# Expert-block input loads issued from the ScalarE queue, and one slot lookup shared by the first two expert matmuls

A Trainium2 kernel in raw Bass, reviewed for correctness before it was run.

## The reference

~~~python
import numpy as np
import jax
import jax.numpy as jnp
def _softmax(x, axis=-1):
    return jax.nn.softmax(x, axis=axis)
def _gelu(x):
    return jax.nn.gelu(x, approximate=True)
def _silu(x):
    return jax.nn.silu(x)
def _sigmoid(x):
    return jax.nn.sigmoid(x)
def _layernorm(x, axis=-1, eps=1e-05):
    m = jnp.mean(x, axis=axis, keepdims=True)
    v = jnp.var(x, axis=axis, keepdims=True)
    return (x - m) / jnp.sqrt(v + eps)
def _scatter_add(tgt, idx, src, axis=0):
    return tgt.at[idx].add(src)
def _segment_sum(src, seg, n):
    return jax.ops.segment_sum(src, seg, n)
kernel_name = 'mk_early_fusion_d1_tok_img768_r4_8e5db4'
def setup_inputs(seed: int=0):
    np.random.seed(seed)
    _w = jnp.asarray
    def _rec_inputs():
        import jax
        import jax.numpy as jnp
        _rk = jax.random.key(seed)
        x = -0.000596345 + 1.00056 * jax.random.normal(jax.random.fold_in(_rk, 1), (2, 3, 64, 64), jnp.float32)
        txt = -0.000190561 + 0.886117 * jax.random.normal(jax.random.fold_in(_rk, 2), (2, 32, 192), jnp.float32)
        return (x, txt)
    x, txt = _rec_inputs()
    def _L0_tok_setup():
        import jax, jax.numpy as jnp
        import numpy as np
        B = 16
        IMG = 64
        CH = 3
        EMBED = 64
        GP = 16
        PRE = [1, 2, 4]
        N_LEVELS = 3
        FUSED = EMBED * N_LEVELS
        def hilbert_flat_indices(n):
            t = np.arange(n * n, dtype=np.int64)
            x = np.zeros(n * n, dtype=np.int64)
            y = np.zeros(n * n, dtype=np.int64)
            s = 1
            while s < n:
                rx = 1 & t // 2
                ry = 1 & (t ^ rx)
                swap = ry == 0
                flip = swap & (rx == 1)
                x = np.where(flip, s - 1 - x, x)
                y = np.where(flip, s - 1 - y, y)
                x2 = np.where(swap, y, x)
                y2 = np.where(swap, x, y)
                x, y = (x2, y2)
                x = x + s * rx
                y = y + s * ry
                t = t // 4
                s *= 2
            return y * n + x
        def _level(x, idx, W, b, p, gp):
            Bsz, C, H, _ = x.shape
            h = H // p
            t = x.reshape(Bsz, C, h, p, h, p).transpose(0, 2, 4, 3, 5, 1).reshape(Bsz, h * h, p * p * C)
            t = t[:, idx]
            t = t.reshape(Bsz, h * h // gp, gp * p * p * C)
            return t @ W.T + b
        def _interp_linear(x, n_out):
            L = x.shape[1]
            pos = (jnp.arange(n_out, dtype=jnp.float32) + 0.5) * (L / n_out) - 0.5
            pos = jnp.clip(pos, 0.0, L - 1)
            i0 = jnp.floor(pos).astype(jnp.int32)
            i1 = jnp.minimum(i0 + 1, L - 1)
            w = (pos - i0).astype(x.dtype)
            return x[:, i0] * (1.0 - w)[None, :, None] + x[:, i1] * w[None, :, None]
        key = jax.random.key(seed)
        ks = jax.random.split(key, 9)
        inp = {'x': jax.random.normal(ks[0], (B, CH, IMG, IMG), jnp.float32)}
        for i, p in enumerate(PRE):
            din = CH * p * p * GP
            inp[f'W{i}'] = jax.random.normal(ks[1 + 2 * i], (EMBED, din), jnp.float32) * din ** (-0.5)
            inp[f'b{i}'] = jax.random.normal(ks[2 + 2 * i], (EMBED,), jnp.float32) * 0.02
        inp['Wf'] = jax.random.normal(ks[7], (FUSED, FUSED), jnp.float32) * FUSED ** (-0.5)
        inp['bf'] = jax.random.normal(ks[8], (FUSED,), jnp.float32) * 0.02
        for i, p in enumerate(PRE):
            inp[f'idx{i}'] = jnp.asarray(hilbert_flat_indices(IMG // p), jnp.int32)
        return inp
    _L0_tok_all = _L0_tok_setup()
    _L0_tok_in = {k: v for k, v in _L0_tok_all.items() if k in ('W0', 'b0', 'W1', 'b1', 'W2', 'b2', 'Wf', 'bf', 'idx0', 'idx1', 'idx2')}
    del _L0_tok_all
    def _L0_attn_setup():
        import jax, jax.numpy as jnp
        import numpy as np
        DIM = 192
        NUM_HEADS = 12
        HEAD_DIM = DIM // NUM_HEADS
        HIDDEN = int(DIM * 4.0)
        EPS = 1e-08
        def layer_norm(x, w, b):
            mu = jnp.mean(x, axis=-1, keepdims=True)
            var = jnp.mean(jnp.square(x - mu), axis=-1, keepdims=True)
            return (x - mu) * jax.lax.rsqrt(var + EPS) * w + b
        def linear_attention(x, qkv_w, qkv_b, proj_w, proj_b):
            B, N, C = x.shape
            qkv = (x @ qkv_w + qkv_b).reshape(B, N, 3, NUM_HEADS, HEAD_DIM)
            qkv = qkv.transpose(2, 0, 3, 1, 4)
            q, k, v = (qkv[0], qkv[1], qkv[2])
            q = jax.nn.elu(q) + 1.0
            k = jax.nn.elu(k) + 1.0
            kv = jnp.einsum('bhsd,bhse->bhde', k, v)
            z = 1.0 / jnp.einsum('bhsd,bhd->bhs', q, k.sum(axis=-2))
            out = jnp.einsum('bhde,bhsd,bhs->bhse', kv, q, z)
            out = out.transpose(0, 2, 1, 3).reshape(B, N, C)
            return out @ proj_w + proj_b
        key = jax.random.key(seed)
        ks = jax.random.split(key, 10)
        s = 0.02
        return {'x': jax.random.normal(ks[0], (16, 1024, DIM), dtype=jnp.float32), 'qkv_w': jax.random.normal(ks[1], (DIM, 3 * DIM), dtype=jnp.float32) * s, 'qkv_b': jnp.zeros((3 * DIM,), dtype=jnp.float32), 'proj_w': jax.random.normal(ks[2], (DIM, DIM), dtype=jnp.float32) * s, 'proj_b': jnp.zeros((DIM,), dtype=jnp.float32), 'fc1_w': jax.random.normal(ks[3], (DIM, HIDDEN), dtype=jnp.float32) * s, 'fc1_b': jnp.zeros((HIDDEN,), dtype=jnp.float32), 'fc2_w': jax.random.normal(ks[4], (HIDDEN, DIM), dtype=jnp.float32) * s, 'fc2_b': jnp.zeros((DIM,), dtype=jnp.float32), 'ln1_w': jnp.ones((DIM,), dtype=jnp.float32), 'ln1_b': jnp.zeros((DIM,), dtype=jnp.float32), 'ln2_w': jnp.ones((DIM,), dtype=jnp.float32), 'ln2_b': jnp.zeros((DIM,), dtype=jnp.float32)}
    _L0_attn_all = _L0_attn_setup()
    _L0_attn_in = {k: v for k, v in _L0_attn_all.items() if k in ('qkv_w', 'qkv_b', 'proj_w', 'proj_b', 'fc1_w', 'fc1_b', 'fc2_w', 'fc2_b', 'ln1_w', 'ln1_b', 'ln2_w', 'ln2_b')}
    del _L0_attn_all
    def _L0_ffn_setup():
        import jax, jax.numpy as jnp
        import numpy as np
        E, TOPK = (32, 2)
        D, HID, BOT, OUT = (192, 512, 64, 192)
        B, S = (2, 128)
        key = jax.random.key(seed)
        ks = jax.random.split(key, 7)
        p = lambda k, shape: jax.random.normal(k, shape, dtype=jnp.float32) * 0.02
        return {'x': jax.random.normal(ks[0], (B, S, D), dtype=jnp.float32), 'gate_w': p(ks[1], (E, D)), 'W1': p(ks[2], (E, D, HID)), 'b1': jnp.zeros((E, HID), jnp.float32), 'W2': p(ks[3], (E, HID, HID)), 'b2': jnp.zeros((E, HID), jnp.float32), 'W3': p(ks[4], (E, HID, BOT)), 'b3': jnp.zeros((E, BOT), jnp.float32), 'Wl': p(ks[5], (E, BOT, OUT)), 'bl': jnp.zeros((E, OUT), jnp.float32)}
    _L0_ffn_all = _L0_ffn_setup()
    _L0_ffn_in = {k: v for k, v in _L0_ffn_all.items() if k in ('gate_w', 'W1', 'b1', 'W2', 'b2', 'W3', 'b3', 'Wl', 'bl')}
    del _L0_ffn_all
    return {'x': x, 'txt': txt, 'L0_tok_W0': _L0_tok_in['W0'], 'L0_tok_b0': _L0_tok_in['b0'], 'L0_tok_W1': _L0_tok_in['W1'], 'L0_tok_b1': _L0_tok_in['b1'], 'L0_tok_W2': _L0_tok_in['W2'], 'L0_tok_b2': _L0_tok_in['b2'], 'L0_tok_Wf': _L0_tok_in['Wf'], 'L0_tok_bf': _L0_tok_in['bf'], 'L0_tok_idx0': _L0_tok_in['idx0'], 'L0_tok_idx1': _L0_tok_in['idx1'], 'L0_tok_idx2': _L0_tok_in['idx2'], 'L0_attn_qkv_w': _L0_attn_in['qkv_w'], 'L0_attn_qkv_b': _L0_attn_in['qkv_b'], 'L0_attn_proj_w': _L0_attn_in['proj_w'], 'L0_attn_proj_b': _L0_attn_in['proj_b'], 'L0_attn_fc1_w': _L0_attn_in['fc1_w'], 'L0_attn_fc1_b': _L0_attn_in['fc1_b'], 'L0_attn_fc2_w': _L0_attn_in['fc2_w'], 'L0_attn_fc2_b': _L0_attn_in['fc2_b'], 'L0_attn_ln1_w': _L0_attn_in['ln1_w'], 'L0_attn_ln1_b': _L0_attn_in['ln1_b'], 'L0_attn_ln2_w': _L0_attn_in['ln2_w'], 'L0_attn_ln2_b': _L0_attn_in['ln2_b'], 'L0_ffn_gate_w': _L0_ffn_in['gate_w'], 'L0_ffn_W1': _L0_ffn_in['W1'], 'L0_ffn_b1': _L0_ffn_in['b1'], 'L0_ffn_W2': _L0_ffn_in['W2'], 'L0_ffn_b2': _L0_ffn_in['b2'], 'L0_ffn_W3': _L0_ffn_in['W3'], 'L0_ffn_b3': _L0_ffn_in['b3'], 'L0_ffn_Wl': _L0_ffn_in['Wl'], 'L0_ffn_bl': _L0_ffn_in['bl']}
def reference(x, txt, L0_tok_W0, L0_tok_b0, L0_tok_W1, L0_tok_b1, L0_tok_W2, L0_tok_b2, L0_tok_Wf, L0_tok_bf, L0_tok_idx0, L0_tok_idx1, L0_tok_idx2, L0_attn_qkv_w, L0_attn_qkv_b, L0_attn_proj_w, L0_attn_proj_b, L0_attn_fc1_w, L0_attn_fc1_b, L0_attn_fc2_w, L0_attn_fc2_b, L0_attn_ln1_w, L0_attn_ln1_b, L0_attn_ln2_w, L0_attn_ln2_b, L0_ffn_gate_w, L0_ffn_W1, L0_ffn_b1, L0_ffn_W2, L0_ffn_b2, L0_ffn_W3, L0_ffn_b3, L0_ffn_Wl, L0_ffn_bl):
    import jax
    import jax.numpy as jnp
    def _L0_tok_ref(x, W0, b0, W1, b1, W2, b2, Wf, bf, idx0, idx1, idx2):
        import jax, jax.numpy as jnp
        import numpy as np
        B = 16
        IMG = 64
        CH = 3
        EMBED = 64
        GP = 16
        PRE = [1, 2, 4]
        N_LEVELS = 3
        FUSED = EMBED * N_LEVELS
        def hilbert_flat_indices(n):
            t = np.arange(n * n, dtype=np.int64)
            x = np.zeros(n * n, dtype=np.int64)
            y = np.zeros(n * n, dtype=np.int64)
            s = 1
            while s < n:
                rx = 1 & t // 2
                ry = 1 & (t ^ rx)
                swap = ry == 0
                flip = swap & (rx == 1)
                x = np.where(flip, s - 1 - x, x)
                y = np.where(flip, s - 1 - y, y)
                x2 = np.where(swap, y, x)
                y2 = np.where(swap, x, y)
                x, y = (x2, y2)
                x = x + s * rx
                y = y + s * ry
                t = t // 4
                s *= 2
            return y * n + x
        def _level(x, idx, W, b, p, gp):
            Bsz, C, H, _ = x.shape
            h = H // p
            t = x.reshape(Bsz, C, h, p, h, p).transpose(0, 2, 4, 3, 5, 1).reshape(Bsz, h * h, p * p * C)
            t = t[:, idx]
            t = t.reshape(Bsz, h * h // gp, gp * p * p * C)
            return t @ W.T + b
        def _interp_linear(x, n_out):
            L = x.shape[1]
            pos = (jnp.arange(n_out, dtype=jnp.float32) + 0.5) * (L / n_out) - 0.5
            pos = jnp.clip(pos, 0.0, L - 1)
            i0 = jnp.floor(pos).astype(jnp.int32)
            i1 = jnp.minimum(i0 + 1, L - 1)
            w = (pos - i0).astype(x.dtype)
            return x[:, i0] * (1.0 - w)[None, :, None] + x[:, i1] * w[None, :, None]
        Ws = [(idx0, W0, b0, PRE[0]), (idx1, W1, b1, PRE[1]), (idx2, W2, b2, PRE[2])]
        outs = [_level(x, idx, W, b, p, GP) for idx, W, b, p in Ws]
        n_tokens = outs[0].shape[1]
        outs = [outs[0]] + [_interp_linear(o, n_tokens) for o in outs[1:]]
        y = jnp.concatenate(outs, axis=-1)
        return y @ Wf.T + bf
    def _L0_attn_ref(x, qkv_w, qkv_b, proj_w, proj_b, fc1_w, fc1_b, fc2_w, fc2_b, ln1_w, ln1_b, ln2_w, ln2_b):
        import jax, jax.numpy as jnp
        import numpy as np
        DIM = 192
        NUM_HEADS = 12
        HEAD_DIM = DIM // NUM_HEADS
        HIDDEN = int(DIM * 4.0)
        EPS = 1e-08
        def layer_norm(x, w, b):
            mu = jnp.mean(x, axis=-1, keepdims=True)
            var = jnp.mean(jnp.square(x - mu), axis=-1, keepdims=True)
            return (x - mu) * jax.lax.rsqrt(var + EPS) * w + b
        def linear_attention(x, qkv_w, qkv_b, proj_w, proj_b):
            B, N, C = x.shape
            qkv = (x @ qkv_w + qkv_b).reshape(B, N, 3, NUM_HEADS, HEAD_DIM)
            qkv = qkv.transpose(2, 0, 3, 1, 4)
            q, k, v = (qkv[0], qkv[1], qkv[2])
            q = jax.nn.elu(q) + 1.0
            k = jax.nn.elu(k) + 1.0
            kv = jnp.einsum('bhsd,bhse->bhde', k, v)
            z = 1.0 / jnp.einsum('bhsd,bhd->bhs', q, k.sum(axis=-2))
            out = jnp.einsum('bhde,bhsd,bhs->bhse', kv, q, z)
            out = out.transpose(0, 2, 1, 3).reshape(B, N, C)
            return out @ proj_w + proj_b
        y = linear_attention(layer_norm(x, ln1_w, ln1_b), qkv_w, qkv_b, proj_w, proj_b)
        x = x + y
        h = layer_norm(x, ln2_w, ln2_b)
        h = jax.nn.gelu(h @ fc1_w + fc1_b, approximate=False) @ fc2_w + fc2_b
        return x + h
    def _L0_ffn_ref(x, gate_w, W1, b1, W2, b2, W3, b3, Wl, bl):
        import jax, jax.numpy as jnp
        import numpy as np
        E, TOPK = (32, 2)
        D, HID, BOT, OUT = (192, 512, 64, 192)
        B, S = (2, 128)
        Bz, Sl, d = x.shape
        xt = x.reshape(-1, d)
        scores = jax.nn.softmax(xt @ gate_w.T, axis=-1)
        topk_w, topk_idx = jax.lax.top_k(scores, TOPK)
        topk_w = topk_w / (topk_w.sum(-1, keepdims=True) + 1e-20)
        gelu = lambda v: jax.nn.gelu(v, approximate=False)
        h = gelu(jnp.einsum('nd,edh->enh', xt, W1) + b1[:, None, :])
        h = gelu(jnp.einsum('enh,ehg->eng', h, W2) + b2[:, None, :])
        z = jnp.einsum('eng,egb->enb', h, W3) + b3[:, None, :]
        out_all = jnp.einsum('enb,ebo->eno', z, Wl) + bl[:, None, :]
        sel = jnp.take_along_axis(out_all.transpose(1, 0, 2), topk_idx[:, :, None], axis=1)
        y = (sel * topk_w[:, :, None]).sum(axis=1)
        return y.reshape(Bz, Sl, OUT)
    h = _L0_tok_ref(x, L0_tok_W0, L0_tok_b0, L0_tok_W1, L0_tok_b1, L0_tok_W2, L0_tok_b2, L0_tok_Wf, L0_tok_bf, L0_tok_idx0, L0_tok_idx1, L0_tok_idx2)
    h = jnp.concatenate([h, txt], axis=1)
    h = h + _L0_attn_ref(_layernorm(h, axis=-1), L0_attn_qkv_w, L0_attn_qkv_b, L0_attn_proj_w, L0_attn_proj_b, L0_attn_fc1_w, L0_attn_fc1_b, L0_attn_fc2_w, L0_attn_fc2_b, L0_attn_ln1_w, L0_attn_ln1_b, L0_attn_ln2_w, L0_attn_ln2_b)
    h = h + _L0_ffn_ref(_layernorm(h, axis=-1), L0_ffn_gate_w, L0_ffn_W1, L0_ffn_b1, L0_ffn_W2, L0_ffn_b2, L0_ffn_W3, L0_ffn_b3, L0_ffn_Wl, L0_ffn_bl)
    return h
_drawn_inputs = setup_inputs
def setup_inputs(seed=0):
    import zlib
    import numpy as np
    out = dict(_drawn_inputs(seed))
    spreads = {'L0_attn_qkv_b': (0.0, 0.468),
     'L0_attn_proj_b': (0.0, 0.1),
     'L0_attn_fc1_b': (0.0, 0.47),
     'L0_attn_fc2_b': (0.0, 0.1),
     'L0_attn_ln1_w': (1.0, 0.6),
     'L0_attn_ln1_b': (0.0, 0.8),
     'L0_attn_ln2_w': (1.0, 0.6),
     'L0_attn_ln2_b': (0.0, 0.8),
     'L0_ffn_b1': (0.0, 0.8),
     'L0_ffn_b2': (0.0, 0.8),
     'L0_ffn_b3': (0.0, 0.8),
     'L0_ffn_bl': (0.0, 0.8)}
    factors = {'L0_tok_b0': 4.508,
     'L0_tok_b1': 4.547,
     'L0_tok_b2': 4.082,
     'L0_attn_qkv_w': 6.664,
     'L0_attn_proj_w': 3.2,
     'L0_ffn_W1': 8.0,
     'L0_ffn_W2': 8.0,
     'L0_ffn_W3': 8.0,
     'L0_ffn_Wl': 8.0}
    for name, (base, spread) in spreads.items():
        noise = np.random.default_rng([zlib.crc32(name.encode()), seed]).standard_normal(out[name].shape)
        drawn = base * np.exp(spread * noise) if base else spread * noise
        out[name] = jnp.asarray(drawn.astype(out[name].dtype))
    for name, factor in factors.items():
        out[name] = (out[name] * factor).astype(out[name].dtype)
    return out
~~~

## The kernel before

This version passed the check below.

Parts that the change does not touch are left out, as marked.

~~~python
from contextlib import ExitStack
import concourse.bass as bass
from concourse import mybir
ALU = mybir.AluOpType
ACT = mybir.ActivationFunctionType
AX_X = mybir.AxisListType.X
F32 = mybir.dt.float32
BF16 = mybir.dt.bfloat16
I32 = mybir.dt.int32
U32 = mybir.dt.uint32
NBATCH, CH, IMG = 2, 3, 64
TXT = 32
EMB = 64
D = 192
NIMG = IMG * IMG // 16
NTOK = NIMG + TXT
HEAD = 16
HID = 768
E = 32
EHID, BOT = 512, 64
LEVELS = ((1, 5, 6), (2, 3, 24), (4, 1, 96))
TC = 96
NC = NBATCH * NTOK // TC
CPB = NTOK // TC
NT = NBATCH * NTOK
DH = D // 2
SLOTS = 128
MAXB = 2 * NT // SLOTS + E
SHARED = 11520
WBUF = 4
NUMBER, ACTIVE, SPENT, EXPERT, SLOT = range(5)
NQ = 42
GROUPS = [(4 * g, min(4, NQ - 4 * g)) for g in range(11)]
PAIRS = [(2 * i, 0 if i < 16 else 1 if i < 20 else 2) for i in range(21)]
def dram_views(a):
# ... lines 36 to 42 left out
    v["i2"] = a["L0_tok_idx2"].rearrange("(p k) -> p k", k=2)
    return v
def column(ap):
    return ap.rearrange("(n o) -> n o", o=1)
def row(ap):
    return ap.rearrange("(o n) -> o n", o=1)
def fusion_kernel(nc, a, out):
    rows = nc.dram_tensor("expert_rows", [(MAXB + 3) * SLOTS, D], F32, kind="Internal").ap()
    dv = dram_views(a)
    out_chunks = out.rearrange("b (c p) d -> (b c) p d", p=TC)
    with ExitStack() as ctx:
        def sb(name, shape, dt=F32):
            return ctx.enter_context(nc.sbuf_tensor(name, shape, dt))
        def sem(name):
            return ctx.enter_context(nc.semaphore(name))
        shared = sb("shared", [128, SHARED])
        def carver(start=0):
            at = [start]
            def carve(name, shape):
# ... lines 62 to 67 left out
                if len(shape) == 3:
                    return v.rearrange("p (a b) -> p a b", b=shape[2])
                return v.rearrange("p (a b c) -> p a b c", b=shape[2], c=shape[3]) if len(shape) == 4 else v
            return carve
        early, late, attn = carver(), carver(), carver(3 * NC * D)
        routing = carver(3 * NC * D + 6 * NT)
        bank = [ctx.enter_context(nc.psum_tensor(f"bank{i}", [128, 512], F32)) for i in range(8)]
# ... lines 75 to 125 left out
        table = sb("table", [1, 5, TC], I32); total = sb("total", [1, 3], I32); total_f = sb("total_f", [1, 2])
        ew1 = sb("ew1", [DH + 1, WBUF, 2, EHID]); ew2 = sb("ew2", [128, WBUF, 4, EHID]); ew3 = sb("ew3", [128, WBUF, 4 * BOT])
        ewl = sb("ewl", [BOT + 1, WBUF, D]); eb2 = sb("eb2", [128, WBUF, EHID])
        zero = sb("zero", [SLOTS, D])
        bx = sb("bx", [SLOTS, D]); bxT = sb("bxT", [DH + 1, 2, SLOTS]); bh1 = sb("bh1", [SLOTS, EHID]); bh1T = sb("bh1T", [128, 4, SLOTS])
        bpre = sb("bpre", [SLOTS, EHID]); bh2 = sb("bh2", [SLOTS, EHID]); bh2T = sb("bh2T", [128, 4, SLOTS])
        bw3 = sb("bw3", [128, 4 * BOT]); bzT = sb("bzT", [BOT + 1, SLOTS]); by = sb("by", [SLOTS, D])
        base = an
        picked_y = h1T[0:TC, :, 0:2 * D].rearrange("p c (k d) -> p c k d", k=2)
# ... lines 135 to 150 left out
        s_dest = sem("row_numbers_ready"); s_fact = sem("facts_ready"); s_tab = sem("tables_spread")
        s_sc = sem("tokens_scattered"); s_xl = sem("block_loaded"); s_xt = sem("block_turned"); s_xc = sem("block_x_ready")
        s_kl = sem("expert_loaded"); s_w1 = sem("block_w1_done"); s_h1 = [sem(f"block_h1_half_{g}") for g in range(2)]
        s_t1 = sem("block_h1_turned"); s_h1T = [sem(f"block_h1T_half_{g}") for g in range(2)]
# ... lines 155 to 158 left out
        s_zd = sem("zeros_stored"); s_yfree = sem("block_y_free")
        s_ew = [sem(f"expert_weights_{s}") for s in range(WBUF)]
        s_pk = sem("rows_picked"); s_o1 = sem("weighted"); s_fin = sem("out_ready"); s_zero = sem("zeros_ready"); s_out = sem("out_stored")
        s_dc = sem("vector_chain"); s_pc = sem("pool_chain"); s_ac = sem("scalar_chain"); s_ones = sem("ones_rows")
        block = ctx.enter_context(nc.Block())
        def lookup(eng, t, at, lo, hi):
            return eng.value_load(table[0:1, t, bass.ds(at, 1)], min_val=lo, max_val=hi)
        def blocks(eng):
            return eng.value_load(total[0:1, 0:1], min_val=2 * NT // SLOTS, max_val=MAXB)
        def blocks_but_one(eng):
            return eng.value_load(total[0:1, 2:3], min_val=2 * NT // SLOTS - 1, max_val=MAXB - 1)
        def chained(eng, s):
            count = [0]
            def link(ins):
                count[0] += 1
                ins.then_inc(s, 1)
                eng.wait_ge(s, count[0])
            return link
        def load_expert(sp, k, s):
            e = lookup(sp, ACTIVE, k, 0, E - 1)
            def at(name):
                return a[name][bass.ds(e, 1)]
            sp.dma_start(ew1[0:DH, s, :, :], at("L0_ffn_W1").rearrange("o (k p) h -> p (o k) h", p=DH)).then_inc(s_ew[s], 16)
            sp.dma_start(ew1[DH:DH + 1, s, 1, :], at("L0_ffn_b1")).then_inc(s_ew[s], 16)
# ... lines 183 to 189 left out
        def _(sp):
# ... lines 191 to 200 left out
            sp.wait_ge(s_zero, 1)
            sp.dma_start(rows.rearrange("(k p) d -> p k d", p=SLOTS),
                         zero[:, :].unsqueeze(1).to_broadcast([SLOTS, MAXB + 3, D])).then_inc(s_zd, 16)
            sp.wait_ge(s_sched, 1)
            rounds = sp.value_load(total[0:1, 1:2], min_val=1, max_val=E // WBUF)
            def tell_loaded(s, loads):
                sp.wait_ge(s_ew[s], loads)
                sp.nop(nofuse=True).then_inc(s_kl, 1)
            with sp.Fori(0, rounds) as i:
                for j in range(WBUF):
                    if j:
                        sp.wait_ge(s_xl, 16)
                    k = sp.snap(i * WBUF + j)
                    sp.wait_ge(s_wl, lookup(sp, SPENT, k, 1, MAXB + 1))
                    sp.nop(nofuse=True)
                    load_expert(sp, k, (j + 1) % WBUF)
                    if j:
                        tell_loaded(j, i * 112 + 112)
# ... lines 219 to 224 left out
        def _(pool):
# ... lines 226 to 260 left out
                pool.dma_start(h[TC - TXT:TC, CPB * b + CPB - 1, :], a["txt"][b]).then_inc(s_txt, 16)
            pool.dma_start(qkv_w[0:DH, :, :], a["L0_attn_qkv_w"].rearrange("(k p) n -> p k n", p=DH)).then_inc(s_aw, 16)
            pool.dma_start(qkv_w[DH:DH + 1, 1, :], row(a["L0_attn_qkv_b"])).then_inc(s_aw, 16)
            pool.dma_start(proj_w[0:DH, :, :], a["L0_attn_proj_w"].rearrange("(k p) n -> p k n", p=DH)).then_inc(s_aw, 16)
            pool.dma_start(proj_w[DH:DH + 1, 1, :], row(a["L0_attn_proj_b"])).then_inc(s_aw, 16)
            for i, name in enumerate(("ln1_w", "ln1_b", "ln2_w", "ln2_b")):
                for k in range(2):
                    pool.dma_start(lnw[:, i, k:k + 1], column(a[f"L0_attn_{name}"][k * DH:(k + 1) * DH])).then_inc(s_aw, 16)
            pool.dma_start(fc1_w[:, :, :], a["L0_attn_fc1_w"].rearrange("(k p) n -> p k n", p=DH)).then_inc(s_aw, 16)
            pool.dma_start(fc2_w[:, :, :], a["L0_attn_fc2_w"].rearrange("(k p) n -> p k n", p=128)).then_inc(s_aw, 16)
            for k in range(6):
                pool.dma_start(fc1_b[:, k:k + 1], column(a["L0_attn_fc1_b"][k * 128:(k + 1) * 128])).then_inc(s_aw, 16)
            pool.dma_start(fc2_bc[:, :], row(a["L0_attn_fc2_b"]).to_broadcast([TC, D])).then_inc(s_aw, 16)
            pool.wait_ge(s_st, 1)
            link(pool.tensor_scalar(var_e[:, :], mv[:, :, 1], 1e-5, None, ALU.add))
            link(pool.tensor_tensor(r1[:, :], var_e[:, :], minus_half[0:TC, :], ALU.pow))
            link(pool.tensor_tensor(rt[:, :], r1[:, :], r1[:, :], ALU.mult))
            link(pool.tensor_tensor(rt[:, :], rt[:, :], mv[:, :, 1], ALU.mult))
            link(pool.tensor_scalar(rt[:, :], rt[:, :], 1e-8, None, ALU.add))
            link(pool.tensor_tensor(r2[:, :], rt[:, :], minus_half[0:TC, :], ALU.pow))
            pool.tensor_tensor(r12[:, :], r1[:, :], r2[:, :], ALU.mult).then_inc(s_r, 1)
            pool.wait_ge(s_r, 1)
            for t in (oT, xT):
                link(pool.memset(t[DH:DH + 1, 1, :], 1.0))
            link(pool.memset(bzT[BOT:BOT + 1, :], 1.0))
            link(pool.memset(bxT[DH:DH + 1, 1, :], 1.0))
            pool.memset(vt[:, :, :, DH:DH + 1], 1.0).then_inc(s_ones, 1)
            pool.wait_ge(s_st, 2)
            link(pool.tensor_scalar(var_e[:, :], mv[:, :, 1], 1e-8, None, ALU.add))
            pool.tensor_tensor(r1[:, :], var_e[:, :], minus_half[0:TC, :], ALU.pow).then_inc(s_r, 1)
            pool.wait_ge(s_aw, 16 * 21)
            for c in range(NC):
                link(pool.tensor_tensor(base[:, c, :], h[:, c, :], x2t[:, c, :], ALU.add))
                pool.tensor_tensor(base[:, c, :], base[:, c, :], fc2_bc[:, :], ALU.add).then_inc(s_base, 1)
            pool.wait_ge(s_st, 3)
            link(pool.tensor_scalar(var_e[:, :], mv[:, :, 1], 1e-5, None, ALU.add))
            pool.tensor_tensor(r1[:, :], var_e[:, :], minus_half[0:TC, :], ALU.pow).then_inc(s_r, 1)
            pool.wait_ge(s_dest, 1)
            pool.wait_ge(s_zd, 16)
            for c in range(NC):
                for k in range(2):
                    pool.indirect_dma_start(out=rows[:, :], out_offset=bass.IndirectOffsetOnAxis(ap=dest[:, c, k:k + 1], axis=0),
                                            in_=norm[:, c, :], in_offset=None).then_inc(s_sc, 16)
            pool.wait_ge(s_sc, 16 * 2 * NC)
            def load_block(b1):
                pool.dma_start(bx[:, :], rows[bass.ds(b1 * SLOTS, SLOTS), :]).then_inc(s_xl, 16)
            def store_block(b1):
                pool.wait_ge(s_by, b1 + 1)
                pool.nop(nofuse=True)
                pool.dma_start(rows[bass.ds(b1 * SLOTS, SLOTS), :], by[:, :]).then_inc(s_ys, 16)
                pool.wait_ge(s_ys, b1 * 16)
                pool.nop(nofuse=True).then_inc(s_yfree, 1)
            pool.nop(nofuse=True).then_inc(s_yfree, 1)
            pool.wait_ge(s_sched, 1)
            nb = blocks(pool)
            load_block(1)
            for b1 in (1, 2):
                pool.wait_ge(s_xt, b1)
                load_block(b1 + 1)
            with pool.Fori(1, nb) as b1:
                pool.wait_ge(s_xt, b1 + 2)
                pool.nop(nofuse=True)
                load_block(b1 + 3)
                store_block(b1)
            store_block(nb)
            for c in range(NC):
                for k in range(2):
                    pool.indirect_dma_start(out=picked_y[:, c, k, :], out_offset=None, in_=rows[:, :],
                                            in_offset=bass.IndirectOffsetOnAxis(ap=dest[:, c, k:k + 1], axis=0)
                                            ).then_inc(s_pk, 16)
        @block.vector
        def _(dve):
            link = chained(dve, s_dc)
            dve.memset(zero[:, :], 0.0).then_inc(s_zero, 1)
            dve.wait_ge(s_idx, 48)
            for (at, n), bits in zip(((0, 32), (32, 8), (40, 2)), (5, 3, 1)):
                dve.tensor_scalar(hi_i[:, at:at + n], idx[:, at:at + n], bits, None, ALU.logical_shift_right)
                last = dve.tensor_scalar(lo_i[:, at:at + n], idx[:, at:at + n], (1 << bits) - 1, None, ALU.bitwise_and)
            link(last)
            dve.tensor_copy(hi_bf[:, :], hi_i[:, :]).then_inc(s_hi, 1)
            link(dve.tensor_copy(lo_f[:, :], lo_i[:, :]))
            dve.wait_ge(s_id, 3)
            for l, (at, n) in enumerate(((0, 32), (32, 8), (40, 2))):
                w = 1 << LEVELS[l][1]
                last = dve.tensor_tensor(lo_mask[l][:, :, :], iota_lo[:, 0:w].unsqueeze(1).to_broadcast([128, n, w]),
                                         lo_f[:, at:at + n].unsqueeze(2).to_broadcast([128, n, w]), ALU.is_equal)
            link(last)
            dve.tensor_scalar(part[:, :], neg_part[:, :], -1.0, None, ALU.mult)
            dve.wait_ge(s_off, 3)
            for l, (t, n) in enumerate(((hat1, 64), (hat2, 16))):
                p = t.shape[0]
                link(dve.tensor_scalar(t[:, :, :], hat_t[0:p, :, :], n / NIMG, 0.5 * n / NIMG - 0.5, ALU.mult, ALU.add))
                dve.tensor_scalar(t[:, :, :], t[:, :, :], 0.0, float(n - 1), ALU.max, ALU.min).then_inc(s_hatp, 1)
            for i, (q, l) in enumerate(PAIRS):
                f, w = LEVELS[l][2], 1 << LEVELS[l][1]
                q0 = q - (0, 32, 40)[l]
                dve.wait_ge(s_gat, i + 1)
                tmp = picked[:, i % 2, :].rearrange("p (k f w) -> p k f w", k=2, w=w)
                link(dve.tensor_tensor(tmp, bank[6 + i % 2][:, 0:384].rearrange("p (k f w) -> p k f w", k=2, w=w),
                                       lo_mask[l][:, q0:q0 + 2, :].unsqueeze(2).to_broadcast([128, 2, f, w]), ALU.mult))
                dst = feat[l][:, :, :].rearrange("p b (k f) -> p k b f", f=f // 2)[:, q0:q0 + 2]
                src = picked[:, i % 2, :].rearrange("p (k b f w) -> p k b f w", k=2, b=2, w=w)
                dve.tensor_reduce(dst, src, AX_X, ALU.add).then_inc(s_pick, 1)
            dve.wait_ge(s_fT, 2)
            dve.tensor_copy(f12T[:, :, :], bank[1][0:96, :].rearrange("p (a q) -> p a q", a=4)).then_inc(s_fTc, 1)
            dve.wait_ge(s_y, 2)
# ... lines 367 to 380 left out
            def normalise(dst, src, scale, c):
                return dve.tensor_scalar(dst[:, c, :], src[:, c, :], mv[:, c, 0:1], scale[:, c:c + 1],
                                         ALU.subtract, ALU.mult)
            def turned(first, k_lnw):
# ... lines 385 to 398 left out
            for c in range(NC):
                last = normalise(an, h, r1, c)
            link(last)
            dve.wait_ge(s_aw, 16 * 21)
            turned(0, 0)
# ... lines 404 to 460 left out
            for c in range(NC):
                last = dve.max(top[:, c, :], sc[:, c, :])
            link(last)
            for c in range(NC):
                last = dve.max_index(topi[:, c, :], top[:, c, :], sc[:, c, :])
            link(last)
            link(dve.tensor_copy(topf[:, :, :], topi[:, :, 0:2]))
            for k in range(2):
                last = dve.tensor_tensor(oneh[:, k, :, :], iota_slot[0:TC, 0:E].unsqueeze(1).to_broadcast([TC, NC, E]),
                                         topf[:, :, k:k + 1].to_broadcast([TC, NC, E]), ALU.is_equal)
            link(last)
            ins = dve.tensor_tensor(sel[:, :, :], oneh[:, 0, :, :], oneh[:, 1, :, :], ALU.add)
            ins.then_inc(s_sel, 1)
# ... lines 474 to 482 left out
            link(dve.tensor_tensor(rank[:, :, :], bank[5][0:TC, NC * E:2 * NC * E].rearrange("p (c e) -> p c e", c=NC),
                                   pre[:, 0:NC, :], ALU.add))
            link(dve.tensor_scalar(due[:, :], pre[:, NC, :], float(SLOTS - 1), None, ALU.add))
            link(dve.tensor_copy(blk_i[:, :], due[:, :]))
            link(dve.tensor_scalar(blk_i[:, :], blk_i[:, :], SLOTS.bit_length() - 1, None, ALU.logical_shift_right))
            dve.tensor_scalar(blk[:, 1, :], pre[:, NC, :], 0.0, None, ALU.is_gt)
            link(dve.tensor_copy(blk[:, 0, :], blk_i[:, :]))
# ... lines 490 to 496 left out
            link(dve.tensor_tensor(before[:, :, :], upto, blk[:, :, :], ALU.subtract))
            link(dve.tensor_scalar(row_0[:, :], before[:, 0, :], 1.0, float(SLOTS), ALU.add, ALU.mult))
            link(dve.tensor_tensor(place[:, :, :], rank[:, :, :], row_0[:, :].unsqueeze(1).to_broadcast([TC, NC, E]), ALU.add))
            for k in range(2):
# ... lines 501 to 503 left out
            dve.nop(nofuse=True).then_inc(s_dest, 1)
            link(dve.tensor_scalar(due[:, :], before[:, 1, :], float(WBUF), None, ALU.add))
            for t, (limit, count) in enumerate(((before[:, 0, :], blk[:, 1, :]), (upto[:, 1, :], ones[0:TC, 0:E]),
                                                (due[:, :], blk[:, 0, :]), (before[:, 0, :], ones[0:TC, 0:E]))):
                last = dve.scalar_tensor_tensor(out=facts[:, t, :], in0=limit, scalar=part[0:TC, 0:1], in1=count,
                                                op0=ALU.is_le, op1=ALU.mult)
            link(last)
            link(dve.tensor_reduce(fact[:, :], facts[:, :, :], AX_X, ALU.add))
            dve.tensor_scalar(fact[:, ACTIVE:ACTIVE + 1], fact[:, ACTIVE:ACTIVE + 1], float(E - 1), None, ALU.min)
# ... lines 513 to 516 left out
            link(dve.tensor_scalar(total[0:1, 2:3], total_f[0:1, 0:1], -1.0, None, ALU.add))
            link(dve.tensor_scalar(total_f[0:1, 1:2], total_f[0:1, 1:2], float(WBUF - 1), None, ALU.add))
            link(dve.tensor_copy(total[0:1, 1:2], total_f[0:1, 1:2]))
            link(dve.tensor_scalar(total[0:1, 1:2], total[0:1, 1:2], WBUF.bit_length() - 1, None, ALU.logical_shift_right))
            dve.wait_ge(s_tab, 1)
            link(dve.tensor_copy(table[0:1, 0:4, :], bank[6][0:1, 0:4 * TC].rearrange("p (t n) -> p t n", t=4)))
            link(dve.tensor_scalar(table[0:1, SLOT, :], table[0:1, NUMBER, :], WBUF - 1, None, ALU.bitwise_and))
            dve.nop(nofuse=True).then_inc(s_sched, 1)
            def copy_turned(dst, src, done):
                for g in range(2):
                    dve.tensor_copy(dst[:, 2 * g:2 * g + 2, :],
                                    src[:, g * 2 * SLOTS:(g + 1) * 2 * SLOTS].rearrange("p (k s) -> p k s", k=2)).then_inc(done[g], 1)
            def copy_h1(b1):
                dve.wait_ge(s_t1, b1)
                dve.nop(nofuse=True)
                copy_turned(bh1T, bank[2], s_h1T)
            def add_b2(b1, at):
                slot = lookup(dve, SLOT, at, 0, WBUF - 1)
                dve.wait_ge(s_w2, b1)
                dve.nop(nofuse=True)
                for g in range(2):
                    f = slice(g * EHID // 2, (g + 1) * EHID // 2)
                    dve.tensor_tensor(bpre[:, f], bank[1][:, f], eb2[:, bass.ds(slot, 1), f].rearrange("p o f -> p (o f)"),
                                      ALU.add).then_inc(s_pre[g], 1)
            def copy_h2(b1):
# ... lines 542 to 544 left out
            def add_b3(b1, at):
                e1 = lookup(dve, EXPERT, at, 1, E)
                dve.wait_ge(s_w3, b1)
                dve.nop(nofuse=True)
                dve.tensor_scalar(bzT[0:BOT, :], bank[5][0:BOT, 0:SLOTS], b3T[:, bass.ds(e1, 1)], None, ALU.add).then_inc(s_z, 1)
            nb = blocks(dve)
            copy_h1(1)
            with dve.Fori(0, nb - 1) as b:
                b1 = dve.snap(b + 1)
                add_b2(b1, b)
                copy_h2(b1)
                copy_h1(b1 + 1)
                add_b3(b1, b)
            add_b2(nb, nb - 1)
            copy_h2(nb)
            add_b3(nb, nb - 1)
            dve.wait_ge(s_pk, 16 * 2 * NC)
            for c in range(NC):
# ... lines 563 to 567 left out
        def _(act):
# ... lines 569 to 591 left out
                for b in range(NBATCH):
                    link(act.activation(t[:, b, :], t[:, b, :], ACT.Abs, bias=o[:, b:b + 1]))
            for t in (hat1, hat2):
                act.activation(t[:, :, :], t[:, :, :], ACT.Relu, scale=-1.0, bias=1.0).then_inc(s_hat, 1)
            act.wait_ge(s_wT, 1)
            act.copy(w2T[:, :, :], bank[0][0:96, :].rearrange("p (g e) -> p g e", g=8)).then_inc(s_wTc, 1)
            act.wait_ge(s_wT, 2)
            act.copy(w0T[:, :], bank[1][0:48, 0:64]).then_inc(s_wTc, 1)
            act.copy(w1T[:, :, :], bank[1][0:96, 64:192].rearrange("p (g e) -> p g e", g=2)).then_inc(s_wTc, 1)
            act.copy(wfT[:, 2, :], bank[1][0:EMB, 192:384]).then_inc(s_wTc, 1)
            act.wait_ge(s_wT, 3)
            act.copy(wfT[:, 0:2, :], bank[2][0:EMB, 0:384].rearrange("p (l d) -> p l d", l=2)).then_inc(s_wTc, 1)
            act.wait_ge(s_wT, 4)
            act.copy(gateT[:, :, :], bank[3][0:DH, 0:64].rearrange("p (k e) -> p k e", k=2)).then_inc(s_wTc, 1)
            act.copy(b3T[:, 1:E + 1], bank[3][0:BOT, 320:352]).then_inc(s_wTc, 1)
            act.wait_ge(s_fT, 1)
            act.copy(f0T[:, :], bank[0][0:48, :]).then_inc(s_fTc, 1)
            act.wait_ge(s_y, 1)
            act.wait_ge(s_tw, 16 * 10)
            act.activation(y0T[:, :], bank[2][0:EMB, :], ACT.Identity, bias=tb[:, 0:1]).then_inc(s_yc, 1)
            act.wait_ge(s_g, 1)
            act.copy(g1[:, :], bank[4][:, 0:D]).then_inc(s_gc, 1)
            act.wait_ge(s_g, 2)
            act.copy(g2[:, :], bank[5][0:32, 0:D]).then_inc(s_gc, 1)
            for i in range(4):
                act.wait_ge(s_q, i + 1)
                if i >= 2:
                    act.wait_ge(s_qc, i - 1)
                act.activation(qe[:, i % 2, :], bank[4 + i][0:DH, 0:NTOK], ACT.Exp).then_inc(s_qe, 1)
            for c in range(NC):
                act.wait_ge(s_kv, c + 1)
                if c >= 2:
                    act.wait_ge(s_kc, c - 1)
                act.activation(ke[:, c % 2, :], bank[c % 2][0:TC, 0:D], ACT.Exp).then_inc(s_vc, 1)
                act.copy(vt[:, c, :, 0:DH], bank[c % 2][0:TC, D:2 * D].rearrange("p (m e) -> p m e", m=2)).then_inc(s_ke, 1)
            for i in range(12):
                f, b = i // 2, i % 2
                act.wait_ge(s_f1, i + 1)
                act.activation(h1T[:, f, b * NTOK:(b + 1) * NTOK], bank[4 + i % 4][:, 0:NTOK], ACT.Gelu,
                               bias=fc1_b[:, f:f + 1]).then_inc(s_f1c, 1)
            act.wait_ge(s_mx, 1)
            act.activation(sc[:, :, :], sc[:, :, :], ACT.Exp).then_inc(s_ex, 1)
            act.wait_ge(s_sched, 1)
            def copy_x(b1):
                act.wait_ge(s_xt, b1)
                act.nop(nofuse=True)
                act.copy(bxT[0:DH, :, :], bank[4][0:DH, 0:2 * SLOTS].rearrange("p (k s) -> p k s", k=2)).then_inc(s_xc, 1)
            def gelu_1(b1):
                act.wait_ge(s_w1, b1)
                act.nop(nofuse=True)
                for g in range(2):
                    f = slice(g * EHID // 2, (g + 1) * EHID // 2)
                    act.activation(bh1[:, f], bank[0][:, f], ACT.Gelu).then_inc(s_h1[g], 1)
            def gelu_2(b1):
                for g in range(2):
                    f = slice(g * EHID // 2, (g + 1) * EHID // 2)
                    act.wait_ge(s_pre[g], b1)
                    act.nop(nofuse=True)
                    act.activation(bh2[:, f], bpre[:, f], ACT.Gelu).then_inc(s_h2[g], 1)
            def fetch_w3(at, fetched=True):
                slot = lookup(act, SLOT, at, 0, WBUF - 1)
                if fetched:
                    act.wait_ge(s_w3, at)
                    act.nop(nofuse=True)
                act.copy(bw3[:, :], ew3[:, bass.ds(slot, 1), :].rearrange("p o f -> p (o f)")).then_inc(s_w3c, 1)
            def copy_y(b1):
                act.wait_ge(s_wl, b1 + 1)
                act.nop(nofuse=True)
                act.wait_ge(s_yfree, b1)
                act.nop(nofuse=True)
                act.copy(by[:, :], bank[6][0:SLOTS, 0:D]).then_inc(s_by, 1)
            act.nop(nofuse=True).then_inc(s_by, 1)
            nb = blocks(act)
            copy_x(1)
            gelu_1(1)
            fetch_w3(0, fetched=False)
            copy_x(2)
            gelu_2(1)
            gelu_1(2)
            copy_x(3)
            fetch_w3(1)
            most = blocks_but_one(act)
            with act.Fori(1, most) as last:
                b1 = act.snap(last + 1)
                gelu_2(b1)
                gelu_1(b1 + 1)
                copy_y(last)
                copy_x(b1 + 2)
                fetch_w3(b1)
            gelu_2(nb)
            copy_y(most)
            copy_y(nb)
        @block.tensor
        def _(pe):
            pe.wait_ge(s_hi, 1)
            pe.wait_ge(s_id, 3)
            def spread(g):
                q, n = GROUPS[g]
                if g >= 2:
                    pe.wait_ge(s_hot, g - 1)
                for k in range(n):
                    ins = pe.matmul(bank[4 + g % 2][:, k * 128:(k + 1) * 128], hi_bf[:, q + k:q + k + 1].to_broadcast([128, 128]),
                                    ident_bf[:, :], start=True, stop=True)
                ins.then_inc(s_bc, 1)
            def gather(g):
                q, n = GROUPS[g]
                pe.wait_ge(s_hot, g + 1)
                if g == 0:
                    pe.wait_ge(s_x, 16)
                if g == 8:
                    pe.wait_ge(s_xr, 12)
                for k in range(0, n, 2):
                    i = (q + k) // 2
                    l = PAIRS[i][1]
                    rows = (x0, x1r, x2r)[l][:, :, :].rearrange("p f w -> p (f w)")
                    if i >= 2:
                        pe.wait_ge(s_pick, i - 1)
                    for kk in range(2):
                        ins = pe.matmul(bank[6 + i % 2][:, kk * D:(kk + 1) * D],
                                        hot[:, g % 2, (k + kk) * 128:(k + kk + 1) * 128], rows, start=True, stop=True)
                    ins.then_inc(s_gat, 1)
            def turn_weights():
# ... lines 714 to 835 left out
                                    xT[0:DH, k, b * NTOK:(b + 1) * NTOK], start=(k == 0), stop=(k == 1))
                ins.then_inc(s_f1, 1)
            pe.wait_ge(s_f1c, 12)
            for c in range(NC):
                if c >= 2:
                    pe.wait_ge(s_h3, c - 1)
                for f in range(6):
                    ins = pe.matmul(bank[c % 2][0:TC, 0:D], h1T[:, f, c * TC:(c + 1) * TC], fc2_w[:, f, :],
                                    start=(f == 0), stop=(f == 5))
                ins.then_inc(s_f2, 1)
            turn_normed(2 * NC)
            pe.wait_ge(s_xT, 12)
            for c in range(NC):
                for k in range(2):
                    ins = pe.matmul(bank[4][0:TC, c * E:(c + 1) * E], xT[0:DH, k, c * TC:(c + 1) * TC], gateT[:, k, :],
                                    start=(k == 0), stop=(k == 1))
            ins.then_inc(s_lg, 1)
            pe.wait_ge(s_sel, 1)
            flat = sel[:, :, :].rearrange("p c e -> p (c e)")
            pe.matmul(bank[5][0:TC, 0:NC * E], ones[0:TC, 0:TC], flat, start=True, stop=True)
            pe.matmul(bank[5][0:TC, NC * E:2 * NC * E], earlier[:, :], flat, start=True, stop=True).then_inc(s_rk, 1)
            pe.wait_ge(s_fact, 1)
            for t in range(4):
                ins = pe.matmul(bank[6][0:1, t * TC:(t + 1) * TC], fact[:, t:t + 1], ident[0:TC, 0:TC], start=True, stop=True)
            ins.then_inc(s_tab, 1)
            pe.wait_ge(s_sched, 1)
            def turn_block(b1):
                pe.wait_ge(s_xl, b1 * 16)
                pe.nop(nofuse=True)
                for k in range(2):
                    ins = pe.transpose(bank[4][0:DH, k * SLOTS:(k + 1) * SLOTS], bx[:, k * DH:(k + 1) * DH], ident[:, :])
                ins.then_inc(s_xt, 1)
            def w1_block(b1, at):
                pe.wait_ge(s_xc, b1)
                pe.nop(nofuse=True)
                slot = lookup(pe, SLOT, at, 0, WBUF - 1)
                pe.wait_ge(s_kl, lookup(pe, NUMBER, at, 1, E))
                pe.nop(nofuse=True)
                for k in range(2):
                    r = DH + k
                    ins = pe.matmul(bank[0][:, :], bxT[0:r, k, :], ew1[0:r, bass.ds(slot, 1), k, :].rearrange("p o f -> p (o f)"),
                                    start=(k == 0), stop=(k == 1))
                ins.then_inc(s_w1, 1)
            def turn_hidden(b1, hidden, ready, to, done):
                for k in range(4):
                    if k % 2 == 0:
                        pe.wait_ge(ready[k // 2], b1)
                        pe.nop(nofuse=True)
                    ins = pe.transpose(to[:, k * SLOTS:(k + 1) * SLOTS], hidden[:, k * 128:(k + 1) * 128], ident[:, :])
                ins.then_inc(done, 1)
            def w2_block(b1, at):
                slot = lookup(pe, SLOT, at, 0, WBUF - 1)
                for k in range(4):
                    if k % 2 == 0:
                        pe.wait_ge(s_h1T[k // 2], b1)
                        pe.nop(nofuse=True)
                    ins = pe.matmul(bank[1][:, :], bh1T[:, k, :], ew2[:, bass.ds(slot, 1), k, :].rearrange("p o f -> p (o f)"),
                                    start=(k == 0), stop=(k == 3))
                ins.then_inc(s_w2, 1)
            def w3_block(b1):
                pe.wait_ge(s_w3c, b1)
                pe.nop(nofuse=True)
                for k in range(4):
                    if k % 2 == 0:
                        pe.wait_ge(s_h2T[k // 2], b1)
                        pe.nop(nofuse=True)
                    ins = pe.matmul(bank[5][0:BOT, 0:SLOTS], bw3[:, k * BOT:(k + 1) * BOT], bh2T[:, k, :], start=(k == 0), stop=(k == 3))
                ins.then_inc(s_w3, 1)
            def wl_block(b1, at):
                slot = lookup(pe, SLOT, at, 0, WBUF - 1)
                pe.wait_ge(s_z, b1)
                pe.nop(nofuse=True)
                pe.wait_ge(s_by, b1)
                pe.nop(nofuse=True)
                pe.matmul(bank[6][:, 0:D], bzT[:, :], ewl[:, bass.ds(slot, 1), :].rearrange("p o f -> p (o f)"),
                          start=True, stop=True).then_inc(s_wl, 1)
            pe.nop(nofuse=True).then_inc(s_wl, 1)
            nb = blocks(pe)
            turn_block(1)
            w1_block(1, 0)
            turn_block(2)
            turn_hidden(1, bh1, s_h1, bank[2], s_t1)
            w2_block(1, 0)
            def to_next_block(b1):
                w1_block(b1 + 1, b1)
                turn_hidden(b1, bh2, s_h2, bank[3], s_t2)
                turn_block(b1 + 2)
                turn_hidden(b1 + 1, bh1, s_h1, bank[2], s_t1)
                w3_block(b1)
            to_next_block(1)
            most = blocks_but_one(pe)
            with pe.Fori(1, most) as last:
                b1 = pe.snap(last + 1)
                w2_block(b1, last)
                wl_block(last, last - 1)
                to_next_block(b1)
            w2_block(nb, nb - 1)
            wl_block(most, most - 1)
            turn_hidden(nb, bh2, s_h2, bank[3], s_t2)
            w3_block(nb)
            wl_block(nb, nb - 1)
_INS = (["x", "txt"] + [f"L0_tok_{n}" for n in ("W0", "b0", "W1", "b1", "W2", "b2", "Wf", "bf", "idx0", "idx1", "idx2")]
        + [f"L0_attn_{n}" for n in ("qkv_w", "qkv_b", "proj_w", "proj_b", "fc1_w", "fc1_b", "fc2_w", "fc2_b",
                                    "ln1_w", "ln1_b", "ln2_w", "ln2_b")]
        + [f"L0_ffn_{n}" for n in ("gate_w", "W1", "b1", "W2", "b2", "W3", "b3", "Wl", "bl")])
def kernel(**inputs):
    import numpy as _np
    import concourse.bacc as _bacc
    from concourse import mybir as _mybir
    from concourse.bass_utils import run_bass_kernel_spmd as _run
    nc = _bacc.Bacc("TRN2", target_bir_lowering=False, num_devices=1)
    arrays, args = {}, {}
    for name in _INS:
        a = _np.ascontiguousarray(inputs[name])
        arrays[f"in_{name}_dram"] = a
        args[name] = nc.dram_tensor(f"in_{name}_dram", a.shape, _mybir.dt.from_np(a.dtype), kind="ExternalInput").ap()
    out = nc.dram_tensor("out_0_dram", (NBATCH, NTOK, D), F32, kind="ExternalOutput").ap()
    fusion_kernel(nc, args, out)
    r = _run(nc, [arrays], core_ids=[0])
    return r.results[0]["out_0_dram"]
~~~

## The change

The per-block load of scattered token rows into `bx` moves from the GpSimd queue to ScalarE's own DMA queue. It is issued inside `copy_x`, as soon as the previous block has been turned, so GpSimd only stores finished blocks. On TensorE, `w1_block` returns the weight slot it looked up, and `w2_block` reuses it at the end of `to_next_block`. This drops one table lookup per block and shortens the loop body.

~~~diff
--- before.py
+++ after.py
@@ -300,11 +300,8 @@
             for c in range(NC):
                 for k in range(2):
                     pool.indirect_dma_start(out=rows[:, :], out_offset=bass.IndirectOffsetOnAxis(ap=dest[:, c, k:k + 1], axis=0),
                                             in_=norm[:, c, :], in_offset=None).then_inc(s_sc, 16)
-            pool.wait_ge(s_sc, 16 * 2 * NC)
-            def load_block(b1):
-                pool.dma_start(bx[:, :], rows[bass.ds(b1 * SLOTS, SLOTS), :]).then_inc(s_xl, 16)
             def store_block(b1):
                 pool.wait_ge(s_by, b1 + 1)
                 pool.nop(nofuse=True)
                 pool.dma_start(rows[bass.ds(b1 * SLOTS, SLOTS), :], by[:, :]).then_inc(s_ys, 16)
@@ -312,16 +309,9 @@
                 pool.nop(nofuse=True).then_inc(s_yfree, 1)
             pool.nop(nofuse=True).then_inc(s_yfree, 1)
             pool.wait_ge(s_sched, 1)
             nb = blocks(pool)
-            load_block(1)
-            for b1 in (1, 2):
-                pool.wait_ge(s_xt, b1)
-                load_block(b1 + 1)
             with pool.Fori(1, nb) as b1:
-                pool.wait_ge(s_xt, b1 + 2)
-                pool.nop(nofuse=True)
-                load_block(b1 + 3)
                 store_block(b1)
             store_block(nb)
             for c in range(NC):
                 for k in range(2):
@@ -631,11 +621,14 @@
                                bias=fc1_b[:, f:f + 1]).then_inc(s_f1c, 1)
             act.wait_ge(s_mx, 1)
             act.activation(sc[:, :, :], sc[:, :, :], ACT.Exp).then_inc(s_ex, 1)
             act.wait_ge(s_sched, 1)
+            def load_block(b1):
+                act.dma_start(bx[:, :], rows[bass.ds(b1 * SLOTS, SLOTS), :]).then_inc(s_xl, 16)
             def copy_x(b1):
                 act.wait_ge(s_xt, b1)
                 act.nop(nofuse=True)
+                load_block(b1 + 1)
                 act.copy(bxT[0:DH, :, :], bank[4][0:DH, 0:2 * SLOTS].rearrange("p (k s) -> p k s", k=2)).then_inc(s_xc, 1)
             def gelu_1(b1):
                 act.wait_ge(s_w1, b1)
                 act.nop(nofuse=True)
@@ -661,8 +654,10 @@
                 act.nop(nofuse=True)
                 act.copy(by[:, :], bank[6][0:SLOTS, 0:D]).then_inc(s_by, 1)
             act.nop(nofuse=True).then_inc(s_by, 1)
             nb = blocks(act)
+            act.wait_ge(s_sc, 16 * 2 * NC)
+            load_block(1)
             copy_x(1)
             gelu_1(1)
             fetch_w3(0, fetched=False)
             copy_x(2)
@@ -875,17 +870,17 @@
                     r = DH + k
                     ins = pe.matmul(bank[0][:, :], bxT[0:r, k, :], ew1[0:r, bass.ds(slot, 1), k, :].rearrange("p o f -> p (o f)"),
                                     start=(k == 0), stop=(k == 1))
                 ins.then_inc(s_w1, 1)
+                return slot
             def turn_hidden(b1, hidden, ready, to, done):
                 for k in range(4):
                     if k % 2 == 0:
                         pe.wait_ge(ready[k // 2], b1)
                         pe.nop(nofuse=True)
                     ins = pe.transpose(to[:, k * SLOTS:(k + 1) * SLOTS], hidden[:, k * 128:(k + 1) * 128], ident[:, :])
                 ins.then_inc(done, 1)
-            def w2_block(b1, at):
-                slot = lookup(pe, SLOT, at, 0, WBUF - 1)
+            def w2_block(b1, slot):
                 for k in range(4):
                     if k % 2 == 0:
                         pe.wait_ge(s_h1T[k // 2], b1)
                         pe.nop(nofuse=True)
@@ -911,26 +906,24 @@
                           start=True, stop=True).then_inc(s_wl, 1)
             pe.nop(nofuse=True).then_inc(s_wl, 1)
             nb = blocks(pe)
             turn_block(1)
-            w1_block(1, 0)
+            slot = w1_block(1, 0)
             turn_block(2)
             turn_hidden(1, bh1, s_h1, bank[2], s_t1)
-            w2_block(1, 0)
+            w2_block(1, slot)
             def to_next_block(b1):
-                w1_block(b1 + 1, b1)
+                slot = w1_block(b1 + 1, b1)
                 turn_hidden(b1, bh2, s_h2, bank[3], s_t2)
                 turn_block(b1 + 2)
                 turn_hidden(b1 + 1, bh1, s_h1, bank[2], s_t1)
                 w3_block(b1)
+                w2_block(b1 + 1, slot)
             to_next_block(1)
             most = blocks_but_one(pe)
             with pe.Fori(1, most) as last:
-                b1 = pe.snap(last + 1)
-                w2_block(b1, last)
                 wl_block(last, last - 1)
-                to_next_block(b1)
-            w2_block(nb, nb - 1)
+                to_next_block(pe.snap(last + 1))
             wl_block(most, most - 1)
             turn_hidden(nb, bh2, s_h2, bank[3], s_t2)
             w3_block(nb)
             wl_block(nb, nb - 1)
~~~

## The check

The check is the build for the chip, then a run in the instruction-level simulator with its race detector on. The run must end, and the outputs must be finite and agree with the reference within bounds. The ways it can end:

A. it passes
B. a data race: two accesses to the same memory (SBUF, PSUM or DRAM) that nothing orders, a PSUM bank conflict among them
C. a semaphore race: a wait that different increments can meet, or an increment or clear that is not ordered with a wait and can change what the wait sees
D. deadlock or hang: instructions wait on each other for ever, whether the build finds the cycle, the simulator stops, or the run times out
E. NaN or inf turns up in an output or on the way
F. wrong values: finite, but they differ from the reference by more than the check allows
G. a read of memory that was never written or still holds another tile's data, or an access out of bounds
H. the build refuses the kernel: no space, an operand or instruction that the hardware rules do not allow, or a check of the builder such as low-precision accumulation
I. the chip stops the program with an error

## The review, before the run

Constants: NC = 6, SLOTS = 128, MAXB = 9 + 32 = 41, and nb lies between 9 and 41.

**Load count.** Before, GpSimd loaded blocks 1, 2 and 3, then b1+3 for b1 = 1..nb-1, which ends at nb+2. Now ScalarE runs `load_block(1)`, then `load_block(b1 + 1)` in each `copy_x`. The calls are `copy_x(1)`, `(2)`, `(3)` and then `copy_x(b1 + 2)` for b1 = 2..nb-1, so loads 1..nb+2 are issued. TensorE turns blocks 1..nb+1 and waits for `s_xl` up to 16·(nb+1). The last load has no reader, as before.

**DRAM bounds.** `most` is at most 40, so `last` ≤ 39, b1 ≤ 40, and the highest block loaded is 43 = MAXB+2. `rows` holds MAXB+3 = 44 blocks. The old GpSimd loop touched the same top block.

**`bx` reuse.** Load b1+1 overwrites `bx` after `act.wait_ge(s_xt, b1)` and its nop. `s_xt` is raised by the second transpose of block b1, so both reads are finished. TensorE reads the new data after `pe.wait_ge(s_xl, b1 * 16)`. Load b1+1 follows turn b1, which followed the full count of load b1. Only one load is therefore in flight on `s_xl`, and partial increments cannot mix.

**`rows` after the scatter.** GpSimd drops its `s_sc` wait, and ScalarE gains `act.wait_ge(s_sc, 16 * 2 * NC)`, which is 192 for twelve scatters. The zero fill is covered because GpSimd waits for `s_zd` before scattering.

GpSimd's stores stay ordered after the scatters. `store_block(1)` needs `s_by` ≥ 2. The nop that gives the first count precedes the `s_sc` wait, but the second count comes from `copy_y(1)`, after it.

**Store against load of one block.** Loads and stores now use different queues. Load b1 completes through `s_xl`, the turn, the expert matmuls, `s_wl`, `copy_y` and `s_by`, and only then does store b1 start. Loads running ahead touch other row blocks. The final gathers follow `s_ys` = 16·nb.

**GpSimd without `s_xt`.** The gathers write `picked_y`, which lies over `h1T`. ScalarE's writes and TensorE's fc2 reads of `h1T` both precede `copy_y`, so the `s_by` wait covers them.

**Bank 4.** Turn b1+1 overwrites what `copy_x(b1)` reads. `w1_block(b1)` waits for `s_xc` ≥ b1 before that turn, so this is closed.

**Deadlock.** Turn b+1 needs load b+1, which now sits in ScalarE's program inside `copy_x(b)`. TensorE already needed `copy_x(b)` for `w1_block(b)`, which precedes turn b+1, and the load precedes the copy. No new cycle arises. The first load waits on the scatters, which need `s_dest` and `s_zd` but nothing later from ScalarE. SP's `wait_ge(s_xl, 16)` is met by that first load.

**TensorE order.** The old stream was w3(1), then [w2(2), wl(1), w1(3), …, w3(2)]. The new one is w3(1), w2(2), then [wl(1), w1(3), …, w3(2), w2(3)]. The sequence is the same with the loop cut elsewhere. The last trip, b1 = nb-1, runs w2(nb), which replaces the removed tail call.

**Slot value.** `w1_block(b1 + 1, b1)` looks up index b1, and the old `w2_block(b1 + 1, ·)` used index b1 too. The register already survived the NUMBER lookup in `w1_block`; it now lives longer, within one trip.

**Operands and numerics.** The load is a plain float32 copy from DRAM to SBUF with a register offset. The Trainium skill's "DMA: Bandwidth & Descriptors" allows plain copies from the ScalarE queue, and SP already issues loads with register offsets. The arithmetic is unchanged, and the zero fill covers padding rows.

**Least trust.** The handover of `rows` across queues deserves the least trust, since GpSimd's ordering after the scatters now rests on ScalarE's wait. The chain above closes it.

A 90%, B 3%, C 1%, D 2%, E 0.5%, F 1%, G 0.5%, H 1.5%, I 0.5%

Forecast: A

## The result

The version failed with a semaphore race.

~~~text
SemaphoreRace: The program ends on core 0 but no engine of the core is ordered after these semaphore increments. Wait for each on core 0 before the program ends (a plain Pool drain also waits for Pool's own DMAs):
  semaphore $161 block_loaded: Activation (I-1560) (incremented it to 528)
~~~

## The repair

A later version passed the same check. Against the failing version:

~~~diff
--- before.py
+++ after.py
@@ -670,18 +670,20 @@
                 b1 = act.snap(last + 1)
                 gelu_2(b1)
                 gelu_1(b1 + 1)
                 copy_y(last)
                 copy_x(b1 + 2)
                 fetch_w3(b1)
             gelu_2(nb)
             copy_y(most)
             copy_y(nb)
+            act.wait_ge(s_xl, nb * 16 + 32)
+            act.nop(nofuse=True)
         @block.tensor
         def _(pe):
             pe.wait_ge(s_hi, 1)
             pe.wait_ge(s_id, 3)
             def spread(g):
                 q, n = GROUPS[g]
                 if g >= 2:
                     pe.wait_ge(s_hot, g - 1)
                 for k in range(n):
~~~

## Why

**The fault.** The last block load that ScalarE issues raises `s_xl`, and no engine ever waits for that last increment. The program can therefore end with the increment not ordered before its end.

**The count.** ScalarE issues `load_block(1)`, and every `copy_x(b1)` then issues `load_block(b1 + 1)`:

- `copy_x(1)`, `copy_x(2)` and `copy_x(3)` issue loads 2, 3 and 4.
- `with act.Fori(1, most) as last:` runs `last` = 1..nb-2, since `most` is nb-1. Each trip takes `b1` = `last`+1 and calls `copy_x(b1 + 2)`, which issues load b1+3.
- In the last trip `b1` is nb-1, so `copy_x(nb + 1)` issues load nb+2.

The final value of `s_xl` is therefore 16·(nb+2). The message gives 528 = 16·33, so in this run nb was 31 and the reported instruction is load 33, issued in the trip where `last` is 29.

**The waits.** TensorE's `pe.wait_ge(s_xl, b1 * 16)` runs for blocks 1..nb+1. The last comes from `turn_block(b1 + 2)` with b1 = nb-1, at 16·32 = 512. SP's visible wait on this semaphore asks only for 16. ScalarE's printed code has no wait on `s_xl`; after the loop it runs `gelu_2(nb)`, `copy_y(most)` and `copy_y(nb)`. The step from 512 to 528 has no waiter, which is what the tool reports for `block_loaded`.

**Why the version before passed.** Its GpSimd code also issued loads 1..nb+2, and TensorE's waits reached the same 16·(nb+1). The increment count and TensorE's last wait did not change; the issuing engine did. The message adds that "a plain Pool drain also waits for Pool's own DMAs". The likely reading is that such a drain at the program's end covered the unread load while it sat on GpSimd's queue. The move to ScalarE took it out of that cover. No such drain is printed, so this remains an inference.

**The repair.** `act.wait_ge(s_xl, nb * 16 + 32)` asks for exactly 16·(nb+2), after ScalarE's last work. ScalarE then cannot finish before load nb+2 has landed. This cures the missing order, because the wait asks for the full count. It does not remove the load that nobody reads: block nb+2 is still fetched into `bx`. Not issuing that load should also remove the unordered increment (not run).

The `act.nop(nofuse=True)` follows the pattern the kernel uses after waits with a register value. Whether the check needs it is not settled.

The repair touches nothing else. The slot that `w1_block` returns, the moved `w2_block` call, the shortened GpSimd loop and the moved `s_sc` wait all stand in the version that passed, so with the final wait in place none of them makes the check fail.

## On a chip

Harm on a chip is unlikely but not excluded, and no chip run is shown. By the code, `copy_y(nb)`, the last stores and the final gathers all follow the issue of the last load, while the Trainium skill's "DMA: Bandwidth & Descriptors" puts a DMA's fixed cost near 2 µs, so the load would normally have landed long before the end. If it did land late, it would write `bx` and raise the semaphore after the program, and that page requires a DMA semaphore to be 0 at its first use.

## The review in hindsight

The review had the decisive numbers and dismissed them. It wrote "so loads 1..nb+2 are issued. TensorE turns blocks 1..nb+1 and waits for `s_xl` up to 16·(nb+1). The last load has no reader, as before." It treated a load without a reader as harmless because the earlier version had one too. It did not ask whether anything waits for that load's completion, or whether the earlier version's safety depended on the engine that issued it.

Setting 16·(nb+2) increments against a highest wait of 16·(nb+1) shows one load left over. Reading ScalarE's code after the loop shows no wait on `s_xl`, and the load's issuer is exactly what the change moved. Those lines were enough to make C the suspect, although the allowance for Pool's own DMAs appears only in the tool's message.

The review's other conclusions, on `bx` reuse, the scatter handover, bank 4 and the slot value, fit the repaired version, which kept all of them and passed.

## What to carry to other kernels

For every semaphore that DMAs raise, compare the final count with the highest value any engine waits for. A prefetch that runs past the last consumer can leave an increment that nothing orders before the program's end. When a DMA moves to another engine's queue, recheck every completion that was never waited for explicitly: the tool's message says a plain Pool drain waits for Pool's own DMAs, and the same leftover load was reported once ScalarE issued it. Either wait for the full count at the end, as the repair does, or do not issue the unread load (not run here).
